# A change to a kernel

A Trainium2 kernel in raw Bass. Each change is traced through the code before it is run; then its result is given, and at the end why.

## The inputs

From the reference program:

~~~python
kernel_name = 'mk_decoder_postln_d1_seqx_r8_e9cbe8'
~~~

The reference program's inputs, by name, type and shape:

~~~text
x: float32 [8, 128, 128]
ctx_1024: float32 [8, 128, 128]
L0_attn_qkv_w: float32 [384, 128]
L0_attn_qkv_b: float32 [384]
L0_attn_proj_w: float32 [128, 128]
L0_attn_proj_b: float32 [128]
L0_attn_rel_emb: float32 [16, 199, 8]
L0_xattn_wq: float32 [128, 128]
L0_xattn_wk: float32 [128, 128]
L0_xattn_wv: float32 [128, 128]
L0_xattn_wo: float32 [128, 128]
L0_ffn_router_w: float32 [64, 128]
L0_ffn_correction_bias: float32 [64]
L0_ffn_up_w: float32 [64, 128, 64]
L0_ffn_down_w: float32 [64, 64, 128]
L0_ffn_shared_up_w: float32 [128, 256]
L0_ffn_shared_down_w: float32 [256, 128]
~~~

## The kernel

This version passes the check below. Parts that the changes do not touch are left out, as marked.

~~~python
from contextlib import ExitStack
import concourse.bass as bass
from concourse import mybir
F32 = mybir.dt.float32
BF16 = mybir.dt.bfloat16
F16 = mybir.dt.float16
F32R = mybir.dt.float32r
ALU = mybir.AluOpType
ACT = mybir.ActivationFunctionType
AX = mybir.AxisListType
NB, L, D = 8, 128, 128
H, HD = 16, 8
NG, GH = 4, 4
MAX_REL = 100
NREL = 2 * MAX_REL - 1
# ... lines 16 to 20 left out
E, TOPK, EG, TOPG = 64, 8, 8, 4
ES = E // EG
IM = 64
NPAIR = E // 2
NSH = 2
# ... lines 26 to 30 left out
NU = NB * NG
STAGES = 2 * NU
LT = 2
LV = LT + 1
M = LV + NG + 1
# ... lines 36 to 41 left out
BACK, TURN, PROJ, TOKENS, USE = 0, 2, 4, 8, 10
NORM = 7
BATCHES = [(range(0, 2), 2), (range(2, 4), 3.5), (range(4, 8), 0.875)]
# ... lines 45 to 50 stand in the diff
PREP_BANKS = [0, 1, 2, 3, 4, 6, 7]
TASKS = (["w_self", "x0", "x1", "q0", "q1", "rel", "k0", "k1", "v0", "v1", "w_cross", "ctx0", "ctx1",
          "vc0", "vc1", "w_router"]
         + [f"bias{n}" for n in range(L // 4)]
         + ["kc0", "kc1"])
def by_vector(task):
    if task.startswith("bias"):
        i = 4 * int(task[4:])
        return i < REL0 or i >= MAX_REL
    return task in ("w_self", "rel", "v0", "v1")
def out_count(task, vector):
    return sum(by_vector(t) == vector for t in TASKS[:TASKS.index(task) + 1])
def piece(n):
# ... lines 64 to 70 stand in the diff
def decoder_layer(nc, x, ctx_in, qkv_w, qkv_b, proj_w, proj_b, rel_emb, wq, wk, wv, wo,
                  router_w, corr, up_w, down_w, sh_up, sh_down, out):
    with ExitStack() as ctx:
        def sb(name, shape, dt=F32):
            return ctx.enter_context(nc.sbuf_tensor(name, shape, dt))
        def sem(name):
            return ctx.enter_context(nc.semaphore(name))
        ps = [ctx.enter_context(nc.psum_tensor(f"bank{n}", [128, 512], F32)) for n in range(8)]
        with ExitStack() as first:
            def sb1(name, shape, dt=F32):
                return first.enter_context(nc.sbuf_tensor(name, shape, dt))
            pos = sb1("pos", [128, H * NB, L])
            k_t = sb1("k_t", [128, NB * L])
            ctx_t = sb1("ctx_t", [128, NB * L])
            w_raw = sb1("w_raw", [128, 4, D])
            wc_raw = sb1("wc_raw", [128, 4, D])
            spread = sb1("spread", [128, 2 * 32 * 128])
        q_spread = spread[:, :].rearrange("p (r i n) -> p r i n", r=2, i=32)
        w_hi = sb("w_hi", [128, 2, E * IM], F32R)
        w_lo = sb("w_lo", [128, 2, E * IM], F32R)
        x2_hi = sb("x2_hi", [128, NB * L], F32R)
        x2_lo = sb("x2_lo", [128, NB * L], F32R)
        sh_hi = sb("sh_hi", [128, 2, NSH * 128], F32R)
        sh_lo = sb("sh_lo", [128, 2, NSH * 128], F32R)
# ... lines 95 to 104 stand in the diff
        unit_hi = sb("unit_hi", [128, R, HT], F32R)
        unit_lo = sb("unit_lo", [128, R, HT], F32R)
        ident = sb("ident", [128, 128])
# ... lines 108 to 115 stand in the diff
        x_tok = sb("x_tok", [128, NB, D])
# ... lines 117 to 123 stand in the diff
        corr_row = sb("corr_row", [128, E])
        shared = sb("shared", [128, 2, NSH * 128])
        w_t = sb("w_t", [128, 4, D])
        wc_t = sb("wc_t", [128, 4, D])
        rw_t = sb("rw_t", [128, E])
# ... lines 129 to 141 stand in the diff
        o_norm = sb("o_norm", [128, 2, D])
        on_t = sb("on_t", [128, 2, D])
        res = sb("res", [128, 2, D])
        stats = sb("stats", [128, 2, 6])
        moments = sb("moments", [128, 2, 2])
        ln_var = sb("ln_var", [128, 2, 1])
# ... lines 148 to 154 stand in the diff
        score = sb("score", [128, HB, E])
        biased = sb("biased", [128, HB, E])
        top_in = sb("top_in", [128, HB, EG, 8])
# ... lines 158 to 181 left out
        loads = ["x0", "x1", "w", "w2", "rel", "rel2", "qkvb", "vb", "pb", "ctx", "c0", "c1", "c2", "c3", "rw", "corr",
                 "sup", "sdn", "piece0", "piece1"]
        ld = {n: sem(f"ld_{n}") for n in loads}
        ident_made = sem("ident_made")
        masks_made = sem("masks_made")
# ... lines 187 to 189 left out
        pool_chain = sem("pool_chain")
        shared_high = sem("shared_high")
# ... lines 192 to 198 stand in the diff
        pv_done = sem("pv_done")
        back_ready = sem("back_ready")
# ... lines 201 to 206 left out
        h_ready = sem("h_ready")
        c_ready = sem("c_ready")
# ... lines 209 to 219 stand in the diff
        pt_out_v = sem("pt_out_v")
        on_ready = sem("on_ready")
# ... lines 222 to 231 left out
        out_a = sem("out_a")
# ... lines 233 to 239 left out
        qc_out = sem("qc_out")
# ... lines 241 to 248 left out
        def bank_of(task):
            return ps[PREP_BANKS[TASKS.index(task) % len(PREP_BANKS)]]
        def wait_split(eng, n):
            eng.wait_ge(w_split_v, min(n + 1, BY_POOL))
            if n >= BY_POOL:
                eng.wait_ge(w_split_p, n + 1 - BY_POOL)
        @block.sync
        def _(sp):
            sp.dma_start(w_raw[:, 0:3, :], qkv_w.rearrange("(c r) d -> r c d", r=128)).then_inc(ld["w"], 16)
            sp.dma_start(w_raw[:, 3, :], proj_w).then_inc(ld["w2"], 16)
# ... lines 259 to 266 stand in the diff
                         rel_v[128:NREL]).then_inc(ld["rel2"], 16)
            sp.dma_start(ctx_tok[:, :, :], ctx_in.rearrange("b i d -> i b d")).then_inc(ld["ctx"], 16)
            sp.dma_start(vb_row[:, :], qkv_b[2 * D:3 * D].partition_broadcast(128)).then_inc(ld["vb"], 16)
            for n, w in enumerate((wq, wk, wv, wo)):
                sp.dma_start(wc_raw[:, n, :], w).then_inc(ld[f"c{n}"], 16)
            sp.dma_start(pb_row[:, :], proj_b.partition_broadcast(128)).then_inc(ld["pb"], 16)
            sp.dma_start(rw_raw[:, :], router_w).then_inc(ld["rw"], 16)
            sp.dma_start(corr_row[:, :], corr.partition_broadcast(128)).then_inc(ld["corr"], 16)
# ... lines 275 to 283 stand in the diff
                if way == 0:
                    sp.dma_start(incoming[:, n % 2, :].rearrange("p (e i) -> p e i", i=IM),
                                 up_w[cols.start // IM:cols.stop // IM].rearrange("e d i -> d e i"))\
                        .then_inc(ld[f"piece{n % 2}"], 16)
                else:
# ... lines 289 to 294 stand in the diff
                             y_out[:, f * HB:(f + 1) * HB, :]).then_inc(stored, 16)
            sp.wait_ge(stored, 32)
        @block.gpsimd
        def _(pool):
            chain = [0]
            def link(ins):
                chain[0] += 1
                ins.then_inc(pool_chain, 1)
                pool.wait_ge(pool_chain, chain[0])
            link(nc.gpsimd.memset(ident[:, :], 0.0))
            nc.gpsimd.affine_select(out=ident[:, :], in_=ident[:, :], compare_op=ALU.not_equal, fill=1.0,
                                    base=0, pattern=[[-1, 128]], channel_multiplier=1).then_inc(ident_made, 1)
# ... lines 307 to 317 stand in the diff
            link(nc.gpsimd.affine_select(out=rel_mask[:, :], in_=rel_mask[:, :], compare_op=ALU.is_ge, fill=-NEG,
# ... lines 319 to 324 stand in the diff
            nc.gpsimd.memset(eps_col[:, :], EPS).then_inc(consts_made, 1)
            nc.gpsimd.memset(gscore[:, :, 8:16], -3.0e38).then_inc(consts_made, 1)
            nc.gpsimd.memset(glist[:, :, TOPG:8], -3.0e38).then_inc(consts_made, 1)
            pool.wait_ge(ld["x0"], 16)
            pool.wait_ge(ld["x1"], 16)
            pool.wait_ge(ld["pb"], 16)
# ... lines 331 to 369 stand in the diff
                    link(nc.gpsimd.memset(some, 0.0))
                    link(nc.gpsimd.affine_select(out=some, in_=some, compare_op=ALU.not_equal, fill=1.0, base=at,
                                                 pattern=[[-2, n], [-1, 2], [0, IM]], channel_multiplier=1))
# ... lines 373 to 378 stand in the diff
                        cols = slice(b * L, (b + 1) * L)
                        pool.wait_ge(xt_out, NB + b + 1)
                        nc.gpsimd.tensor_tensor(x2_lo[:, cols], x2_t[:, cols], x2_hi[:, cols],
                                                ALU.subtract).then_inc(x2_split, 1)
                if k >= 0:
# ... lines 384 to 386 left out
                    nc.gpsimd.tensor_tensor(unit_lo[:, k % R], unit[:, k % 3], unit_hi[:, k % R],
                                            ALU.subtract).then_inc(lo_ready, 1)
        @block.tensor
        def _(pe):
            def start(task):
                n = TASKS.index(task)
                if n >= len(PREP_BANKS):
                    before = TASKS[n - len(PREP_BANKS)]
                    v = by_vector(before)
                    pe.wait_ge(out_v if v else out_a, out_count(before, v))
            def transposes(task, blocks, rows=128):
                start(task)
                for n, src in enumerate(blocks):
                    cols = src.shape[0]
                    last = nc.tensor.transpose(bank_of(task)[:, n * 128:n * 128 + cols], src, ident[0:cols, 0:cols])
                last.then_inc(task_done, 1)
            def project(task, w, src, half):
                start(task)
                nc.tensor.matmul(bank_of(task)[:, :], w, src[:, half * HT:(half + 1) * HT],
                                 start=True, stop=True).then_inc(task_done, 1)
            def values(task, w, src, half):
                start(task)
                for n in range(HB):
                    b = half * HB + n
                    last = nc.tensor.matmul(bank_of(task)[:, n * D:(n + 1) * D], src[:, b * L:(b + 1) * L], w,
                                            start=True, stop=True)
                last.then_inc(task_done, 1)
            pe.wait_ge(ident_made, 1)
# ... lines 415 to 420 stand in the diff
            transposes("x1", [x_tok[:, b, :] for b in range(HB, NB)])
            pe.wait_ge(out_v, out_count("w_self", True))
            pe.wait_ge(out_a, out_count("x0", False))
# ... lines 424 to 432 stand in the diff
            values("v1", w_t[:, 2, :], x_t, 1)
            for n in range(4):
                pe.wait_ge(ld[f"c{n}"], 16)
            transposes("w_cross", [wc_raw[:, n, :] for n in range(4)])
            pe.wait_ge(ld["ctx"], 16)
            transposes("ctx0", [ctx_tok[:, b, :] for b in range(HB)])
            transposes("ctx1", [ctx_tok[:, b, :] for b in range(HB, NB)])
            pe.wait_ge(out_a, out_count("ctx1", False))
            values("vc0", wc_t[:, 2, :], ctx_t, 0)
            values("vc1", wc_t[:, 2, :], ctx_t, 1)
            pe.wait_ge(ld["rw"], 16)
            transposes("w_router", [rw_raw[:, :]])
            pe.wait_ge(out_v, out_count("rel", True))
            for n in range(L // 4):
                start(f"bias{n}")
                if n % 8 == 0:
                    pe.wait_ge(spread_ready, n // 8 + 1)
# ... lines 450 to 454 left out
                last.then_inc(task_done, 1)
            project("kc0", wc_t[:, 1, :], ctx_t, 0)
            project("kc1", wc_t[:, 1, :], ctx_t, 1)
            pe.wait_ge(out_v, sum(by_vector(t) for t in TASKS))
            pe.wait_ge(out_a, sum(not by_vector(t) for t in TASKS) - 2)
# ... lines 460 to 462 left out
            def product(bank, w, act, first, last):
                for n, (a, b) in enumerate(((0, 0), (1, 0), (0, 1))):
                    ins = nc.tensor.matmul(bank, w[a], act[b], start=(first and n == 0), stop=(last and n == 2),
                                           skip_group_check=True)
# ... lines 467 to 491 stand in the diff
            def transpose_probs(U):
                pe.wait_ge(exp_done, U + 1)
                if U >= 1:
                    wait_probs(U - 1)
                for h4 in range(GH):
                    last = nc.tensor.transpose(ps[BP][:, h4 * L:(h4 + 1) * L],
                                               probs[:, U % 3, h4 * L:(h4 + 1) * L], ident[:, :])
                last.then_inc(probst_ready, 1)
            def values_of(U):
                B, g = U // NG, U % NG
                wait_probs(U)
                if g == 0 and B >= 1:
# ... lines 504 to 510 stand in the diff
                pe.wait_ge(ot_out, B + 1)
                if B >= 1:
                    pe.wait_ge(on_ready, B)
                for g in range(NG):
                    last = nc.tensor.transpose(ps[BM][:, g * 128:(g + 1) * 128], o_t[:, B % 2, g * 128:(g + 1) * 128],
                                               ident[:, :])
                last.then_inc(back_ready, 1)
            def turn_outputs(B):
                pe.wait_ge(on_ready, B + 1)
                if B >= 2:
                    pe.wait_ge(xt_out, B - 1)
                if NG * B + M + TURN > CT[0]:
                    pe.wait_ge(ct_out, 1)
                nc.tensor.transpose(ps[BN][:, 0:128], o_norm[:, B % 2, :], ident[:, :]).then_inc(ont_ready, 1)
            def read_tokens(B):
                pe.wait_ge(qc_out, B + 1) if B < NB else pe.wait_ge(logit_exp, B - NB + 1)
# ... lines 527 to 535 left out
            def turn_tokens(B):
# ... lines 537 to 541 left out
                nc.tensor.transpose(ps[BN][:, 0:D], src, ident[:, :]).then_inc(xt_ready, 1)
# ... lines 543 to 554 left out
            def turn_weights(f):
                pe.wait_ge(comb_ready, f + 2)
                pe.wait_ge(ont_out, min((CT[f] - M - TURN) // NG + 1, 2 * NB))
                pe.wait_ge(xt_out, min((CT[f] - M - TOKENS) // NG + 1, 2 * NB))
# ... lines 559 to 603 left out
            def turn_y(f):
                pe.wait_ge(y_out_t, f + 1)
                if f == 0:
                    pe.wait_ge(on_ready, 2 * NB)
# ... lines 608 to 636 left out
        def _(act):
            chain = [0]
            def link(ins):
                chain[0] += 1
                ins.then_inc(a_chain, 1)
                act.wait_ge(a_chain, chain[0])
            act.preload_act_table_set("natural_log_exp_and_others")
            def done(task):
                act.wait_ge(task_done, TASKS.index(task) + 1)
# ... lines 646 to 659 stand in the diff
                nc.scalar.copy(v_aug[:, 1, f * HB:(f + 1) * HB, :, 0:HD].rearrange("p b h d -> p (b h) d"),
                               done(f"vc{f}").rearrange("p (n d) -> p n d", d=HD)).then_inc(out_a, 1)
            nc.scalar.copy(rw_t[:, :], done("w_router")[:, 0:E]).then_inc(out_a, 1)
            for n in range(L // 4):
# ... lines 664 to 669 stand in the diff
            def exps(U):
                act.wait_ge(max_ready, U + 1)
                if U >= 3:
                    act.wait_ge(probst_ready, U - 2)
                for h4 in range(GH):
                    last = nc.scalar.activation(probs[:, U % 3, h4 * L:(h4 + 1) * L],
                                                ps[BS[U % 3]][:, h4 * L:(h4 + 1) * L], ACT.Exp,
                                                bias=neg_max[:, U % 4, h4:h4 + 1])
                last.then_inc(exp_done, 1)
            def probs_out(U):
# ... lines 680 to 682 left out
                nc.scalar.copy(probs_t[:, U % 3, :], ps[BP][:, :]).then_inc(pt_out_a, 1)
            def outputs_out(B):
                act.wait_ge(pv_done, NG * (B + 1))
                if B >= 2:
                    act.wait_ge(back_ready, B - 1)
                nc.scalar.copy(o_t[:, B % 2, :], ps[BO][:, :]).then_inc(ot_out, 1)
            def turned_out(B):
# ... lines 690 to 692 left out
                nc.scalar.copy(on_t[:, B % 2, :], ps[BN][:, 0:128]).then_inc(ont_out, 1)
            def deviation(B):
                act.wait_ge(mom_ready, B + 1)
                link(nc.scalar.activation(ln_var[:, B % 2], moments[:, B % 2, 1:2], ACT.Ln, bias=eps_col[:, :]))
                nc.scalar.activation(rstd[:, B % 2], ln_var[:, B % 2], ACT.Exp, scale=-0.5).then_inc(rstd_ready, 1)
            def tokens_out(B):
# ... lines 699 to 702 left out
                if B == NB:
                    act.wait_ge(task_done, len(TASKS))
                dst = x1_t[:, b % 2, :] if B < NB else x2_t[:, b * L:(b + 1) * L]
                if B >= NB:
                    nc.scalar.copy(x2_hi[:, b * L:(b + 1) * L], ps[BN][:, 0:D])
                nc.scalar.copy(dst, ps[BN][:, 0:D]).then_inc(xt_out, 1)
            def queries_out(B):
# ... lines 710 to 718 stand in the diff
                        act.wait_ge(exp_read, (b - HB) // 2 + 1)
                    nc.scalar.activation(r_exp[:, b % HB, :], ps[BX][:, 0:E], ACT.Exp, scale=-1.0)\
                        .then_inc(logit_exp, 1)
            def weights_out(f):
                act.wait_ge(ct_ready, f + 1)
                nc.scalar.copy(comb_t[:, f * HT:(f + 1) * HT], ps[BN][:, 0:HT // 2].bitcast(F16)).then_inc(ct_out, 1)
            def squares(k):
# ... lines 726 to 730 left out
                nc.scalar.activation(relu_sb[:, :], ps[BH[k % 2]][:, :], ACT.Relu).then_inc(relu_ready, 1)
# ... lines 732 to 735 left out
            def y_copy(f):
# ... lines 737 to 739 left out
                nc.scalar.copy(y_t[:, :], ps[(BO, BN)[f]][:, :]).then_inc(y_out_t, 1)
# ... lines 741 to 767 left out
        def _(dve):
            chain = [0]
            def link(ins):
                chain[0] += 1
                ins.then_inc(v_chain, 1)
                dve.wait_ge(v_chain, chain[0])
# ... lines 774 to 778 left out
                    dve.wait_ge(v_chain, chain[0])
            def done(task):
# ... lines 781 to 794 stand in the diff
                src = q_t[:, 32 * NB * c:32 * NB * (c + 1)].rearrange("p (i b) -> p i b", b=NB)
                for h in range(H):
# ... lines 797 to 805 stand in the diff
                                        vb_row[:, :].rearrange("p (h d) -> p h d", h=H).unsqueeze(1)
                                        .broadcast_to([128, HB, H, HD]), ALU.add).then_inc(out_v, 1)
            def bias_out(n):
                nc.vector.tensor_tensor(pos[:, :, 4 * n:4 * n + 4], done(f"bias{n}").rearrange("p (i r) -> p r i", i=4),
                                        rel_mask[:, 4 * n:4 * n + 4].unsqueeze(1).broadcast_to([128, H * NB, 4]),
                                        ALU.add).then_inc(out_v, 1)
            dve.wait_ge(out_a, out_count("q0", False))
            spread_queries(0)
            dve.wait_ge(ld["vb"], 16)
# ... lines 815 to 832 stand in the diff
                dve.wait_ge(scores_ready, U + 1)
                if U >= 4:
                    dve.wait_ge(exp_done, U - 3)
                nc.vector.tensor_reduce(neg_max[:, U % 4, :], ps[BS[U % 3]][:, :].rearrange("p (h j) -> p h j", h=GH),
                                        AX.X, ALU.max, negate=True).then_inc(max_ready, 1)
            def probs_out(U):
# ... lines 839 to 841 left out
                nc.vector.tensor_copy(probs_t[:, U % 3, :], ps[BP][:, :]).then_inc(pt_out_v, 1)
            def normalise(B):
                dve.wait_ge(back_ready, B + 1)
                if B >= 2:
# ... lines 846 to 854 stand in the diff
                    dve.wait_ge(xb_made, 1)
                base = (x_tok if B < NB else x1_tok)[:, B % NB, :]
                link(nc.vector.tensor_tensor(res[:, B % 2, :], ps[BX][:, 0:D], base, ALU.add))
                link(nc.vector.bn_stats(stats[:, B % 2, :], res[:, B % 2, :]))
                nc.vector.bn_aggr(moments[:, B % 2, :], stats[:, B % 2, :]).then_inc(mom_ready, 1)
            def layer_norm(B):
                dve.wait_ge(rstd_ready, B + 1)
                dst = (x1_tok if B < NB else x2_tok)[:, B % NB, :]
                nc.vector.tensor_scalar(dst, res[:, B % 2, :], moments[:, B % 2, 0:1], rstd[:, B % 2, :],
                                        ALU.subtract, ALU.mult).then_inc(x_norm, 1)
            def route(q, part):
                seqs = BATCHES[q][0]
                size, first = len(seqs), seqs[0] % HB
                all_n = slice(first, first + size)
                settle()
                if part == 0:
                    dve.wait_ge(logit_exp, seqs[-1] + 1)
                    dve.wait_ge(ld["corr"], 16)
# ... lines 873 to 935 left out
            def split_weights(n):
                dve.wait_ge(w_high, n + 1)
                if n == 0:
                    dve.wait_ge(shared_high, 1)
                    nc.vector.tensor_tensor(sh_lo[:, :, :], shared[:, :, :], sh_hi[:, :, :], ALU.subtract)
                way, cols = piece(n)
                nc.vector.tensor_tensor(w_lo[:, way, cols], incoming[:, n % 2], w_hi[:, way, cols],
                                        ALU.subtract).then_inc(w_split_v, 1)
            def units(k):
# ... lines 945 to 948 left out
                if c >= 0:
                    n = f * NPAIR + c
                    dve.wait_ge(c_ready, n + 1)
                    ins = nc.vector.tensor_tensor(unit[:, k % 3], ps[BC[n % 2]][:, :], sq[:, k % 2], ALU.mult)
# ... lines 953 to 974 left out
            def y_norm(f):
                dve.wait_ge(yrstd_ready, f + 1)
                for n in range(HB):
                    last = nc.vector.tensor_scalar(y_out[:, f * HB + n, :], y_res[:, n, :], y_mom[:, n, 0:1],
                                                   y_rstd[:, n:n + 1], ALU.subtract, ALU.mult)
                last.then_inc(y_done, 1)
            for s in range(STEPS):
                k = s - MOE0
                for m, part in ((M + BACK + 1, normalise), (M + PROJ + 1, residual), (M + NORM, layer_norm)):
                    if (s - m) % NG == 0 and 0 <= (s - m) // NG < 2 * NB:
                        part((s - m) // NG)
# ... lines 986 to 990 left out
                    units(k)
                for q, (_, rate) in enumerate(BATCHES):
# ... lines 993 to 1005 stand in the diff
                    y_residual(0, 0)
                if k == CH + LD + 4:
# ... lines 1008 to 1033 left out
~~~

## The check

Each version is built for the chip and then run in the instruction-level simulator with its race detector on. The run must end, and the outputs must be finite and agree with the reference within bounds. A version can fail by a data race, a semaphore race, a deadlock, NaN or inf, wrong values, a read of memory that it has not written, or a refusal by the build. The simulator fills memory that was never written with NaN and refuses most reads of bytes that still belong to an earlier tile.

## Change 1, to the kernel above

~~~diff
--- before.py
+++ after.py
@@ -45,6 +45,9 @@
 ROUTE0 = [NG * (NB + seqs[-1]) + M + USE + 2 for seqs, _ in BATCHES]
 CT = [ROUTE0[1] + 5, ROUTE0[2] + 17]
 BY_POOL = 6
+REPS = 3
+ROWS = REPS * HD
+RING = 2
 REST2 = 2 * NB
 BS, BX, BP, BO, BM, BN = (1, 4, 0), 2, 3, 5, 6, 7
 BH, BC = (0, 1), (3, 4)
@@ -64,7 +67,9 @@
     size = 2 * E * IM // NB
     return n // (NB // 2), slice(n % (NB // 2) * size, (n % (NB // 2) + 1) * size)
 def probs_by_vector(U):
-    return U % (2 if U < NU else 4) == 0
+    return U % 4 != 3 if U < NU else U % 2 == 0
+def head_of(g, h4):
+    return 4 * h4 + g
 def probs_copied(U):
     v = probs_by_vector(U)
     return v, sum(probs_by_vector(n) == v for n in range(U + 1))
@@ -95,10 +100,12 @@
         with ExitStack() as second:
             def sb2(name, shape, dt=F32):
                 return second.enter_context(nc.sbuf_tensor(name, shape, dt))
-            k_bd = sb2("k_bd", [128, 2, 2, GH, L], F32R)
-            q_bd = sb2("q_bd", [128, 2, 2, NG, L], F32R)
-            kc_hi = sb2("kc_hi", [128, NB * L])
             incoming = sb2("incoming", [128, 2, 2 * E * IM // NB])
+            probs = sb2("probs", [128, 3, 512])
+            probs_t = sb2("probs_t", [128, 3, 512])
+            x1_t = sb2("x1_t", [128, 2, L])
+            behind = sb2("behind", [128, 768])
+            k_bd1 = sb2("k_bd1", [128, NG, GH, L], F32R)
         relu_sb = sb("relu_sb", [128, HT])
         sq = sb("sq", [128, 2, HT])
         unit = sb("unit", [128, 3, HT])
@@ -108,8 +115,6 @@
         identb = sb("identb", [128, 128], BF16)
         ident_h = sb("ident_h", [128, 128], F16)
         head_mask = sb("head_mask", [128, H])
-        slot_mask = sb("slot_mask", [128, GH])
-        group_mask = sb("group_mask", [128, NG])
         rel_mask = sb("rel_mask", [128, L])
         causal = sb("causal", [128, L], BF16)
         select = sb("select", [128, NPAIR, 2, IM], F16)
@@ -117,7 +122,10 @@
         ctx_tok = sb("ctx_tok", [128, NB, D])
         rw_raw = sb("rw_raw", [E, D])
         rel_raw = sb("rel_raw", [128, 2, D])
-        qkvb_col = sb("qkvb_col", [128, 3])
+        rel_perm = sb("rel_perm", [128, 2, D])
+        qkvb_raw = sb("qkvb_raw", [2, D])
+        qkvb_perm = sb("qkvb_perm", [2, D])
+        qkvb_col = sb("qkvb_col", [128, 2])
         kb_col = sb("kb_col", [128, 1])
         vb_row = sb("vb_row", [128, D])
         pb_row = sb("pb_row", [128, D])
@@ -129,13 +137,16 @@
         rel_t = sb("rel_t", [128, 2 * L])
         x_t = sb("x_t", [128, NB * L])
         q_t = sb("q_t", [128, NB * L])
-        kc_t = sb("kc_t", [128, NB * L])
+        k_bd0 = sb("k_bd0", [128, NG, GH, L], F32R)
+        q_stk = sb("q_stk", [128, RING, NG, L], F32R)
+        k_bd = (k_bd0, k_bd1)
+        kc_t = k_t
         v_aug = sb("v_aug", [128, 2, NB, H, NV])
         k_hi = sb("k_hi", [128, NB * L])
         q_hi = sb("q_hi", [128, NB * L])
-        qc_t = q_t
-        probs = sb("probs", [128, 3, 512])
-        probs_t = sb("probs_t", [128, 3, 512])
+        q_dram, k_dram, qc_dram, kc_dram = (
+            nc.dram_tensor(f"{n}_dram", (GH, REPS, HD * NG, NB * L), F32, kind="Internal").ap()
+            for n in ("q", "k", "qc", "kc"))
         neg_max = sb("neg_max", [128, 4, GH])
         o_t = sb("o_t", [128, 2, 512])
         rden = sb("rden", [128, 2, H])
@@ -148,7 +159,6 @@
         rstd = sb("rstd", [128, 2, 1])
         eps_col = sb("eps_col", [128, 1])
         x1_tok = x2_tok = x_tok
-        x1_t = sb("x1_t", [128, 2, L])
         x2_t = x_t
         r_exp = sb("r_exp", [128, HB, E])
         r_one = sb("r_one", [128, HB, E])
@@ -192,7 +202,15 @@
         w_high = sem("w_high")
         w_split_p = sem("w_split_p")
         lo_ready = sem("lo_ready")
-        qk_ready = sem("qk_ready")
+        zeroed = sem("zeroed")
+        k_split = sem("k_split")
+        q_split = sem("q_split")
+        qc_split = sem("qc_split")
+        k_kept = sem("k_kept")
+        q_kept = sem("q_kept")
+        qc_kept = [sem(f"qc_kept{n}") for n in range(2)]
+        kc_kept = sem("kc_kept")
+        stack_here = [sem(f"stack_here{r}") for r in range(RING)]
         task_done = sem("task_done")
         scores_ready = sem("scores_ready")
         probst_ready = sem("probst_ready")
@@ -209,11 +227,12 @@
         down_done = sem("down_done")
         y_ready = sem("y_ready")
         yback_ready = sem("yback_ready")
-        heads_split = sem("heads_split")
-        qc_split = sem("qc_split")
         bank_zero = sem("bank_zero")
         out_v = sem("out_v")
-        groups_made = sem("groups_made")
+        heads_made = sem("heads_made")
+        rel_ordered = sem("rel_ordered")
+        bias_ordered = sem("bias_ordered")
+        bias_col = sem("bias_col")
         spread_ready = sem("spread_ready")
         v_chain = sem("v_chain")
         max_ready = sem("max_ready")
@@ -259,8 +278,7 @@
             for f in range(2):
                 sp.dma_start(x_tok[:, f * HB:(f + 1) * HB, :],
                              x[f * HB:(f + 1) * HB].rearrange("b i d -> i b d")).then_inc(ld[f"x{f}"], 16)
-            sp.dma_start(qkvb_col[:, :], qkv_b.rearrange("(c r) -> r c", r=128),
-                         allow_slow_non_contiguous=True).then_inc(ld["qkvb"], 16)
+            sp.dma_start(qkvb_raw[:, :], qkv_b[0:2 * D].rearrange("(c r) -> c r", r=128)).then_inc(ld["qkvb"], 16)
             rel_v = rel_emb.rearrange("h m d -> m h d")
             sp.dma_start(rel_raw[:, 0, :].rearrange("m (h d) -> m h d", h=H), rel_v[0:128]).then_inc(ld["rel"], 16)
             sp.dma_start(rel_raw[0:NREL - 128, 1, :].rearrange("m (h d) -> m h d", h=H),
@@ -275,9 +293,25 @@
             sp.dma_start(shared[:, 0, :], sh_up).then_inc(ld["sup"], 16)
             sp.dma_start(shared[:, 1, :].rearrange("p (c d) -> p c d", c=NSH),
                          sh_down.rearrange("(c i) d -> i c d", c=NSH)).then_inc(ld["sdn"], 16)
-            for n in range(NB):
-                if n == 0:
-                    sp.wait_ge(task_done, TASKS.index(f"bias{L // 4 - 1}") + 1)
+            def keep(store, parts, kept):
+                for part, what in enumerate(parts):
+                    for h4 in range(GH):
+                        sp.dma_start(store[h4, part], what[32 * h4:32 * (h4 + 1), :]).then_inc(kept, 16)
+            def gather(B):
+                b, r = B % NB, B % RING
+                cols = slice(b * L, (b + 1) * L)
+                if B >= RING:
+                    sp.wait_ge(scores_ready, NG * (B - RING + 1))
+                queries, keys = (q_dram, k_dram) if B < NB else (qc_dram, kc_dram)
+                for h4 in range(GH):
+                    rows = slice(32 * h4, 32 * h4 + ROWS)
+                    sp.dma_start(k_bd[r][rows, :, h4, :].bitcast(F32),
+                                 keys[h4, :, :, cols].rearrange("s (d g) t -> (s d) g t", g=NG))\
+                        .then_inc(stack_here[r], 16)
+                    sp.dma_start(q_stk[rows, r].bitcast(F32),
+                                 queries[h4, :, :, cols].rearrange("s (d g) t -> (s d) g t", g=NG))\
+                        .then_inc(stack_here[r], 16)
+            def load_piece(n):
                 if n >= 2:
                     wait_split(sp, n - 2)
                 way, cols = piece(n)
@@ -289,6 +323,35 @@
                     sp.dma_start(incoming[:, n % 2, :].rearrange("p (c d) -> p c d", d=D),
                                  down_w.rearrange("(c e) i d -> (e i) c d", e=2)[:, cols.start // D:cols.stop // D])\
                         .then_inc(ld[f"piece{n % 2}"], 16)
+            sp.wait_ge(k_split, 2)
+            keep(k_dram, (k_hi, k_hi, k_t), k_kept)
+            sp.wait_ge(q_split, 2)
+            keep(q_dram, (q_hi, q_t, q_hi), q_kept)
+            sp.wait_ge(k_kept, 16 * REPS * GH)
+            sp.wait_ge(q_kept, 16 * REPS * GH)
+            sp.wait_ge(zeroed, 2)
+            gather(0)
+            sp.wait_ge(zeroed, 3)
+            gather(1)
+            load_piece(0)
+            load_piece(1)
+            for B in range(RING, 2 * NB):
+                if B == 3:
+                    sp.wait_ge(k_split, 4)
+                    keep(kc_dram, (k_hi, k_hi, kc_t), kc_kept)
+                if B == NB:
+                    sp.wait_ge(kc_kept, 16 * REPS * GH)
+                if B >= NB:
+                    sp.wait_ge(qc_kept[B % 2], 16 * REPS * ((B - NB) // 2 + 1))
+                gather(B)
+                if 0 <= B - 6 < NB:
+                    b = B - 6
+                    sp.wait_ge(qc_split, 2 * (b + 1))
+                    cols = slice(b * L, (b + 1) * L)
+                    for part, what in enumerate((q_hi, q_t, q_hi)):
+                        sp.dma_start(qc_dram[:, part, :, cols], what[:, cols]).then_inc(qc_kept[b % 2], 16)
+                if 2 <= B - 7 < NB:
+                    load_piece(B - 7)
             for f in range(2):
                 sp.wait_ge(y_done, f + 1)
                 sp.dma_start(out[f * HB:(f + 1) * HB].rearrange("b i d -> i b d"),
@@ -307,11 +370,6 @@
             pool.wait_ge(ident_made, 1)
             nc.gpsimd.tensor_copy(identb[:, :], ident[:, :]).then_inc(pads_made, 1)
             nc.gpsimd.tensor_copy(ident_h[:, :], ident[:, :]).then_inc(pads_made, 1)
-            link(nc.gpsimd.memset(head_mask[:, :], 1.0))
-            link(nc.gpsimd.affine_select(out=head_mask[:, :], in_=head_mask[:, :], compare_op=ALU.is_ge, fill=0.0,
-                                         base=0, pattern=[[-HD, H]], channel_multiplier=1))
-            nc.gpsimd.affine_select(out=head_mask[:, :], in_=head_mask[:, :], compare_op=ALU.is_ge, fill=0.0,
-                                    base=HD - 1, pattern=[[HD, H]], channel_multiplier=-1).then_inc(masks_made, 1)
             nc.gpsimd.memset(rel_t[:, :], 0.0).then_inc(pads_made, 1)
             nc.gpsimd.memset(v_aug[:, :, :, :, HD:NV], 1.0).then_inc(pads_made, 1)
             link(nc.gpsimd.memset(rel_mask[:, :], 0.0))
@@ -319,6 +377,8 @@
                                          base=MAX_REL - 1, pattern=[[1, L]], channel_multiplier=-1))
             nc.gpsimd.affine_select(out=rel_mask[:, :], in_=rel_mask[:, :], compare_op=ALU.is_ge, fill=-NEG,
                                     base=MAX_REL - 1, pattern=[[-1, L]], channel_multiplier=1).then_inc(masks_made, 1)
+            nc.gpsimd.memset(k_bd0[:, :, :, :].bitcast(F32), 0.0).then_inc(zeroed, 1)
+            nc.gpsimd.memset(q_stk[:, :, :, :].bitcast(F32), 0.0).then_inc(zeroed, 1)
             link(nc.gpsimd.memset(causal[:, :], 0.0))
             nc.gpsimd.affine_select(out=causal[:, :], in_=causal[:, :], compare_op=ALU.is_ge, fill=CAUSAL,
                                     base=0, pattern=[[-1, L]], channel_multiplier=1).then_inc(consts_made, 1)
@@ -331,39 +391,22 @@
             pool.wait_ge(task_done, TASKS.index("x1") + 1)
             nc.gpsimd.tensor_tensor(x_tok[:, :, :], x_tok[:, :, :],
                                     pb_row[:, :].unsqueeze(1).broadcast_to([128, NB, D]), ALU.add).then_inc(xb_made, 1)
+            pool.wait_ge(out_a, out_count("k1", False))
+            nc.gpsimd.tensor_copy(k_hi[:, :].bitcast(F32R), k_t[:, :]).then_inc(k_split, 1)
+            pool.wait_ge(k_split, 1)
+            nc.gpsimd.tensor_tensor(k_t[:, :], k_t[:, :], k_hi[:, :], ALU.subtract).then_inc(k_split, 1)
+            pool.wait_ge(spread_ready, 4)
+            nc.gpsimd.tensor_copy(q_hi[:, :].bitcast(F32R), q_t[:, :]).then_inc(q_split, 1)
+            pool.wait_ge(q_split, 1)
+            nc.gpsimd.tensor_tensor(q_t[:, :], q_t[:, :], q_hi[:, :], ALU.subtract).then_inc(q_split, 1)
+            pool.wait_ge(task_done, TASKS.index(f"bias{L // 4 - 1}") + 1)
+            nc.gpsimd.memset(k_bd1[:, :, :, :].bitcast(F32), 0.0).then_inc(zeroed, 1)
+            pool.wait_ge(out_a, sum(not by_vector(t) for t in TASKS))
+            pool.wait_ge(k_kept, 16 * REPS * GH)
+            nc.gpsimd.tensor_copy(k_hi[:, :].bitcast(F32R), kc_t[:, :]).then_inc(k_split, 1)
+            pool.wait_ge(k_split, 3)
+            nc.gpsimd.tensor_tensor(kc_t[:, :], kc_t[:, :], k_hi[:, :], ALU.subtract).then_inc(k_split, 1)
             for B in range(2 * NB):
-                b, r = B % NB, B % 2
-                cols = slice(b * L, (b + 1) * L)
-                if B >= 2:
-                    pool.wait_ge(scores_ready, 4 * (B - 1))
-                if B == 0:
-                    pool.wait_ge(groups_made, 2)
-                    pool.wait_ge(task_done, TASKS.index(f"bias{L * 3 // 16 - 1}") + 1)
-                if B in (0, NB):
-                    pool.wait_ge(heads_split, 2 if B == 0 else 3)
-                for part, keys in enumerate((k_hi if B < NB else kc_hi, k_t if B < NB else kc_t)):
-                    nc.gpsimd.tensor_tensor(k_bd[:, part, r], keys[:, cols].unsqueeze(1).broadcast_to([128, GH, L]),
-                                            slot_mask[:, :].unsqueeze(2).broadcast_to([128, GH, L]),
-                                            ALU.mult).then_inc(qk_ready, 1)
-                if B >= NB:
-                    pool.wait_ge(qc_split, b + 1)
-                for part, queries in enumerate((q_hi, q_t)):
-                    nc.gpsimd.tensor_tensor(q_bd[:, part, r], queries[:, cols].unsqueeze(1).broadcast_to([128, NG, L]),
-                                            group_mask[:, :].unsqueeze(2).broadcast_to([128, NG, L]),
-                                            ALU.mult).then_inc(qk_ready, 1)
-                if B >= NB:
-                    if b == 0:
-                        pool.wait_ge(ld["sup"], 16)
-                        pool.wait_ge(ld["sdn"], 16)
-                        pool.wait_ge(scores_ready, NU)
-                        nc.gpsimd.tensor_copy(sh_hi[:, :, :], shared[:, :, :]).then_inc(shared_high, 1)
-                    way, cols = piece(b)
-                    pool.wait_ge(ld[f"piece{b % 2}"], 16 * (b // 2 + 1))
-                    nc.gpsimd.tensor_copy(w_hi[:, way, cols], incoming[:, b % 2]).then_inc(w_high, 1)
-                    if b >= BY_POOL:
-                        pool.wait_ge(w_high, b + 1)
-                        nc.gpsimd.tensor_tensor(w_lo[:, way, cols], incoming[:, b % 2], w_hi[:, way, cols],
-                                                ALU.subtract).then_inc(w_split_p, 1)
                 if B < NB:
                     n = NPAIR // NB
                     some, at = select[:, B * n:(B + 1) * n], -2 * B * n
@@ -373,6 +416,29 @@
                     nc.gpsimd.affine_select(out=some, in_=some, compare_op=ALU.not_equal, fill=1.0 / LO,
                                             base=at - E, pattern=[[-2, n], [-1, 2], [0, IM]],
                                             channel_multiplier=1).then_inc(consts_made, 1)
+                if 0 <= B - 5 < NB:
+                    b = B - 5
+                    cols = slice(b * L, (b + 1) * L)
+                    pool.wait_ge(qc_out, b + 1)
+                    nc.gpsimd.tensor_copy(q_hi[:, cols].bitcast(F32R), q_t[:, cols]).then_inc(qc_split, 1)
+                    pool.wait_ge(qc_split, 2 * b + 1)
+                    nc.gpsimd.tensor_tensor(q_t[:, cols], q_t[:, cols], q_hi[:, cols], ALU.subtract)\
+                        .then_inc(qc_split, 1)
+                if B >= NB:
+                    b = B - NB
+                    if b == 0:
+                        pool.wait_ge(ld["sup"], 16)
+                        pool.wait_ge(ld["sdn"], 16)
+                        pool.wait_ge(scores_ready, NU)
+                        pool.wait_ge(kc_kept, 16 * REPS * GH)
+                        nc.gpsimd.tensor_copy(sh_hi[:, :, :], shared[:, :, :]).then_inc(shared_high, 1)
+                    way, cols = piece(b)
+                    pool.wait_ge(ld[f"piece{b % 2}"], 16 * (b // 2 + 1))
+                    nc.gpsimd.tensor_copy(w_hi[:, way, cols], incoming[:, b % 2]).then_inc(w_high, 1)
+                    if b >= BY_POOL:
+                        pool.wait_ge(w_high, b + 1)
+                        nc.gpsimd.tensor_tensor(w_lo[:, way, cols], incoming[:, b % 2], w_hi[:, way, cols],
+                                                ALU.subtract).then_inc(w_split_p, 1)
             for k in range(-1, 2 * CH):
                 if k in (-1, REST2):
                     for b in range(0 if k < 0 else HB, HB if k < 0 else NB):
@@ -415,6 +481,8 @@
             pe.wait_ge(ld["w"], 16)
             pe.wait_ge(ld["w2"], 16)
             transposes("w_self", [w_raw[:, n, :] for n in range(4)])
+            pe.wait_ge(bias_ordered, 1)
+            nc.tensor.transpose(ps[5][:, 0:2], qkvb_perm[:, :], ident[0:2, 0:2]).then_inc(bias_col, 1)
             pe.wait_ge(ld["x0"], 16)
             transposes("x0", [x_tok[:, b, :] for b in range(HB)])
             pe.wait_ge(ld["x1"], 16)
@@ -424,9 +492,8 @@
             project("q0", w_t[:, 0, :], x_t, 0)
             pe.wait_ge(out_a, out_count("x1", False))
             project("q1", w_t[:, 0, :], x_t, 1)
-            pe.wait_ge(ld["rel"], 16)
-            pe.wait_ge(ld["rel2"], 16)
-            transposes("rel", [rel_raw[:, 0, :], rel_raw[0:NREL - 128, 1, :]])
+            pe.wait_ge(rel_ordered, 1)
+            transposes("rel", [rel_perm[:, 0, :], rel_perm[0:NREL - 128, 1, :]])
             project("k0", w_t[:, 1, :], x_t, 0)
             project("k1", w_t[:, 1, :], x_t, 1)
             values("v0", w_t[:, 2, :], x_t, 0)
@@ -467,25 +534,24 @@
                 return ins
             def scores(U):
                 B, g = U // NG, U % NG
-                b, r, bank = B % NB, B % 2, ps[BS[U % 3]]
+                b, r, bank = B % NB, B % RING, ps[BS[U % 3]]
                 if U == 2:
                     pe.wait_ge(out_a, sum(not by_vector(t) for t in TASKS))
                 if U >= 3:
                     pe.wait_ge(exp_done, U - 2)
                 if g == 0:
-                    pe.wait_ge(qk_ready, 4 * (B + 1))
+                    pe.wait_ge(stack_here[r], 16 * 2 * GH * (B // RING + 1))
                 if U < NU:
                     for h4 in range(GH):
-                        row = (g * GH + h4) * NB + b
+                        row = head_of(g, h4) * NB + b
                         nc.tensor.matmul(bank[:, h4 * L:(h4 + 1) * L], pos[:, row, :], ident[:, :],
                                          start=(h4 == 0), stop=False, is_transpose=True, skip_group_check=True)
                 else:
                     nc.tensor.matmul(bank[:, :].rearrange("p (h j) -> p h j", h=GH), identb[:, :],
                                      causal[:, :].unsqueeze(1).broadcast_to([128, GH, L]), start=True, stop=False,
                                      skip_group_check=True)
-                last = product(bank[:, :], [q_bd[:, n, r, g, :] for n in range(2)],
-                               [k_bd[:, n, r].rearrange("p h j -> p (h j)") for n in range(2)], False, True)
-                last.then_inc(scores_ready, 1)
+                nc.tensor.matmul(bank[:, :], q_stk[:, r, g, :], k_bd[r][:, g].rearrange("p h j -> p (h j)"),
+                                 start=False, stop=True, skip_group_check=True).then_inc(scores_ready, 1)
             def wait_probs(U):
                 v, n = probs_copied(U)
                 pe.wait_ge(pt_out_v if v else pt_out_a, n)
@@ -504,7 +570,7 @@
                     pe.wait_ge(ot_out, B)
                 for h4 in range(GH):
                     last = nc.tensor.matmul(ps[BO][32 * h4:32 * h4 + NV, g * L:(g + 1) * L],
-                                            v_aug[:, B // NB, B % NB, g * GH + h4, :],
+                                            v_aug[:, B // NB, B % NB, head_of(g, h4), :],
                                             probs_t[:, U % 3, h4 * L:(h4 + 1) * L], start=True, stop=True)
                 last.then_inc(pv_done, 1)
             def back(B):
@@ -646,14 +712,19 @@
                 return bank_of(task)[:, :]
             nc.scalar.copy(x_t[:, 0:HT], done("x0")).then_inc(out_a, 1)
             nc.scalar.copy(x_t[:, HT:], done("x1")).then_inc(out_a, 1)
-            act.wait_ge(ld["qkvb"], 16)
+            act.wait_ge(bias_col, 1)
+            link(nc.scalar.copy(qkvb_col[:, :], ps[5][:, 0:2]))
             nc.scalar.activation(q_t[:, 0:HT], done("q0"), ACT.Identity, bias=qkvb_col[:, 0:1]).then_inc(out_a, 1)
             nc.scalar.activation(q_t[:, HT:], done("q1"), ACT.Identity, bias=qkvb_col[:, 0:1]).then_inc(out_a, 1)
             link(nc.scalar.mul(kb_col[:, :], qkvb_col[:, 1:2], SCALE))
             for f in range(2):
                 nc.scalar.activation(k_t[:, f * HT:(f + 1) * HT], done(f"k{f}"), ACT.Identity, bias=kb_col[:, :],
                                      scale=SCALE).then_inc(out_a, 1)
-            nc.scalar.copy(wc_t[:, :, :].rearrange("p c d -> p (c d)"), done("w_cross")).then_inc(out_a, 1)
+            for c in range(2):
+                nc.scalar.copy(wc_t[:, c, :].rearrange("p (h d g) -> p h d g", h=GH, g=NG),
+                               done("w_cross")[:, c * D:(c + 1) * D].rearrange("p (h g d) -> p h d g", h=GH, g=NG))
+            nc.scalar.copy(wc_t[:, 2:4, :].rearrange("p c d -> p (c d)"), done("w_cross")[:, 2 * D:4 * D])\
+                .then_inc(out_a, 1)
             nc.scalar.copy(ctx_t[:, 0:HT], done("ctx0")).then_inc(out_a, 1)
             nc.scalar.copy(ctx_t[:, HT:], done("ctx1")).then_inc(out_a, 1)
             for f in range(2):
@@ -664,6 +735,7 @@
                 if not by_vector(f"bias{n}"):
                     nc.scalar.copy(pos[:, :, 4 * n:4 * n + 4],
                                    done(f"bias{n}").rearrange("p (i r) -> p r i", i=4)).then_inc(out_a, 1)
+            act.wait_ge(k_kept, 16 * REPS * GH)
             nc.scalar.mul(kc_t[:, 0:HT], done("kc0"), SCALE).then_inc(out_a, 1)
             nc.scalar.mul(kc_t[:, HT:], done("kc1"), SCALE).then_inc(out_a, 1)
             act.wait_ge(consts_made, 4)
@@ -710,9 +782,9 @@
                 b = B % NB
                 if B < NB:
                     act.wait_ge(q_ready, b + 1)
-                    act.wait_ge(qk_ready, 4 * (b + 1))
-                    nc.scalar.activation(q_hi[:, b * L:(b + 1) * L].bitcast(F32R), ps[BX][:, 0:L], ACT.Identity)
-                    nc.scalar.copy(qc_t[:, b * L:(b + 1) * L], ps[BX][:, 0:L]).then_inc(qc_out, 1)
+                    if b == 0:
+                        act.wait_ge(q_kept, 16 * REPS * GH)
+                    nc.scalar.copy(q_t[:, b * L:(b + 1) * L], ps[BX][:, 0:L]).then_inc(qc_out, 1)
                 else:
                     act.wait_ge(logit_ready, b + 1)
                     if b in (HB, HB + 2):
@@ -781,14 +853,30 @@
                 dve.wait_ge(task_done, TASKS.index(task) + 1)
                 return bank_of(task)[:, :]
             nc.vector.memset(ps[BO][:, :], 0.0).then_inc(bank_zero, 1)
-            dve.wait_ge(masks_made, 1)
-            nc.vector.tensor_reduce(slot_mask[:, :], head_mask[:, :].rearrange("p (g h) -> p h g", g=NG),
-                                    AX.X, ALU.add).then_inc(groups_made, 1)
-            nc.vector.tensor_reduce(group_mask[:, :], head_mask[:, :].rearrange("p (g h) -> p g h", g=NG),
-                                    AX.X, ALU.add).then_inc(groups_made, 1)
-            nc.vector.tensor_copy(w_t[:, :, :].rearrange("p c d -> p (c d)"), done("w_self")).then_inc(out_v, 1)
+            dve.wait_ge(ident_made, 1)
+            nc.vector.tensor_reduce(head_mask[:, :].rearrange("p (h g) -> p h g", g=NG),
+                                    ident[:, :].rearrange("p (h d g) -> p h g d", h=GH, g=NG),
+                                    AX.X, ALU.add).then_inc(heads_made, 1)
+            dve.wait_ge(ld["qkvb"], 16)
+            nc.vector.tensor_copy(qkvb_perm[:, :].rearrange("p (h d g) -> p h d g", h=GH, g=NG),
+                                  qkvb_raw[:, :].rearrange("p (h g d) -> p h d g", h=GH, g=NG))\
+                .then_inc(bias_ordered, 1)
+            for c in range(2):
+                nc.vector.tensor_copy(w_t[:, c, :].rearrange("p (h d g) -> p h d g", h=GH, g=NG),
+                                      done("w_self")[:, c * D:(c + 1) * D]
+                                      .rearrange("p (h g d) -> p h d g", h=GH, g=NG))
+            nc.vector.tensor_copy(w_t[:, 2:4, :].rearrange("p c d -> p (c d)"), done("w_self")[:, 2 * D:4 * D])\
+                .then_inc(out_v, 1)
+            dve.wait_ge(ld["rel"], 16)
+            nc.vector.tensor_copy(rel_perm[:, 0, :].rearrange("p (h d g) -> p h d g", h=GH, g=NG),
+                                  rel_raw[:, 0, :].rearrange("p (h g d) -> p h d g", h=GH, g=NG))
+            dve.wait_ge(ld["rel2"], 16)
+            nc.vector.tensor_copy(rel_perm[0:NREL - 128, 1, :].rearrange("p (h d g) -> p h d g", h=GH, g=NG),
+                                  rel_raw[0:NREL - 128, 1, :].rearrange("p (h g d) -> p h d g", h=GH, g=NG))\
+                .then_inc(rel_ordered, 1)
             dve.wait_ge(pads_made, 3)
             nc.vector.tensor_copy(rel_t[:, REL0:REL0 + NREL], done("rel")[:, 0:NREL]).then_inc(out_v, 1)
+            dve.wait_ge(heads_made, 1)
             def spread_queries(c):
                 if c >= 2:
                     dve.wait_ge(task_done, TASKS.index(f"bias{8 * (c - 1) - 1}") + 1)
@@ -797,9 +885,6 @@
                     last = nc.vector.tensor_scalar(q_spread[:, c % 2, :, h * NB:(h + 1) * NB], src,
                                                    head_mask[:, h:h + 1], None, ALU.mult)
                 last.then_inc(spread_ready, 1)
-            def split_heads(hi, t, cols):
-                link(nc.vector.tensor_copy(hi[:, cols].bitcast(F32R), t[:, cols]))
-                return nc.vector.tensor_tensor(t[:, cols], t[:, cols], hi[:, cols], ALU.subtract)
             def values_out(half):
                 nc.vector.tensor_tensor(v_aug[:, 0, half * HB:(half + 1) * HB, :, 0:HD],
                                         done(f"v{half}").rearrange("p (b h d) -> p b h d", b=HB, h=H),
@@ -815,18 +900,12 @@
             values_out(0)
             values_out(1)
             spread_queries(1)
-            dve.wait_ge(masks_made, 2)
+            dve.wait_ge(masks_made, 1)
             for n in range(L // 4):
                 if n == 7:
                     dve.wait_ge(out_a, out_count("q1", False))
                 if n in (7, 16):
                     spread_queries(2 + (n > 8))
-                if n == 10:
-                    dve.wait_ge(out_a, out_count("k1", False))
-                    split_heads(k_hi, k_t, slice(0, NB * L)).then_inc(heads_split, 1)
-                if n == 17:
-                    dve.wait_ge(spread_ready, 4)
-                    split_heads(q_hi, q_t, slice(0, NB * L)).then_inc(heads_split, 1)
                 if by_vector(f"bias{n}"):
                     bias_out(n)
             def maxima(U):
@@ -846,9 +925,10 @@
                     dve.wait_ge(ont_ready, B - 1)
                 o = ps[BM][:, :].rearrange("p (h c) -> p h c", h=H)
                 link(nc.vector.reciprocal(rden[:, B % 2, :], o[:, :, HD]))
-                nc.vector.tensor_tensor(o_norm[:, B % 2, :].rearrange("p (h d) -> p h d", h=H), o[:, :, 0:HD],
-                                        rden[:, B % 2, :].unsqueeze(2).broadcast_to([128, H, HD]), ALU.mult)\
-                    .then_inc(on_ready, 1)
+                nc.vector.tensor_tensor(o_norm[:, B % 2, :].rearrange("p (h g d) -> p g h d", h=GH, g=NG),
+                                        o[:, :, 0:HD].rearrange("p (g h) d -> p g h d", g=NG),
+                                        rden[:, B % 2, :].rearrange("p (g h) -> p g h", g=NG).unsqueeze(3)
+                                        .broadcast_to([128, NG, GH, HD]), ALU.mult).then_inc(on_ready, 1)
             def residual(B):
                 dve.wait_ge(proj_ready, B + 1)
                 if B == 0:
@@ -993,13 +1073,6 @@
                     for part in range(PARTS):
                         if s - ROUTE0[q] == int(part / rate):
                             route(q, part)
-                if s == 2:
-                    split_heads(kc_hi, kc_t, slice(0, NB * L)).then_inc(heads_split, 1)
-                if (s - M - USE - 3) % NG == 0 and 0 <= (s - M - USE - 3) // NG < NB:
-                    b = (s - M - USE - 3) // NG
-                    dve.wait_ge(qc_out, b + 1)
-                    nc.vector.tensor_tensor(q_t[:, b * L:(b + 1) * L], q_t[:, b * L:(b + 1) * L],
-                                            q_hi[:, b * L:(b + 1) * L], ALU.subtract).then_inc(qc_split, 1)
                 if (s - NG * NB - 2) % NG == 0 and 0 <= (s - NG * NB - 2) // NG < BY_POOL:
                     split_weights((s - NG * NB - 2) // NG)
                 if k == CH + LD + 3:
~~~

### Trace

1. Diff in order.
 - Constants: `REPS = 3`, `ROWS` 24, `RING = 2`; new `probs_by_vector`; `head_of(g, h4) = 4*h4+g`.
 - Memory: `second` becomes incoming, probs, probs_t, x1_t, behind, k_bd1. New `rel_perm`, `qkvb_raw`, `qkvb_perm`, `k_bd0`, `q_stk`; `kc_t = k_t`; four DRAM tensors.
 - Semaphores: `zeroed`, `k_split`, `q_split`, `qc_split`, `*_kept`, `stack_here`, `heads_made`, `rel_ordered`, `bias_ordered`, `bias_col`.
 - sync: `keep`, `gather`, `load_piece` and their loop.
 - gpsimd: hi/lo splits and zero fills instead of block-diagonal products.
 - tensor: bias transpose into `ps[5]`, permuted rel, one matmul per score bank.
 - scalar and vector: permuting copies, `head_mask` by reduction, new head order in `normalise`.

2. Space. `first` holds 64+4+4+2+2+32 = 108 KiB per partition. The later tiles lie over it: w_hi and w_lo on `pos`, x2_hi on `k_t`, x2_lo on `ctx_t`, sh_hi/sh_lo on w_raw/wc_raw, then `second` on `spread`. New `second` is 8+6+6+1+3+8 = 32 KiB, the size of `spread`. Could k_bd1 (24..32 KiB) reach `ident`? `ident` is live together with `spread` in the passing code, so it cannot start before 32 KiB there. No overlap. Persistent tiles lose about 17 KiB and gain 14.

3. `kc_t = k_t` in memory that becomes x2_hi. Scalar writes kc_t after `act.wait_ge(k_kept, 16 * REPS * GH)`: 12 DMAs, 192, matching. Pool rewrites k_hi after the same wait and `out_a` complete. x2_hi is first written by `tokens_out(8)`, which follows cross scores of sequence 0, which need `gather(8)`, issued after `sp.wait_ge(kc_kept, 192)`. Ordered.

4. `spread` overlays. k_bd1 is zeroed after `task_done` of the last bias; pieces 0 and 1 load after `zeroed >= 3`. probs is written only after `max_ready`, thus after a score matmul that PE issues behind every bias task; the Trainium skill (TensorE) says matmuls complete in program order. Closed.

5. `incoming` now lies under relu_sb, sq and unit[0], where MoE writes early. Can Relu at k=0 hit pieces 6 or 7, which Pool still reads? Pool computes `x2_lo` for k=-1 after its whole B loop, and only then increments `x2_split`. The up product takes x2_lo as an operand, so PE needs those increments before the first `h_ready`, and Relu follows it. PE's exact wait line is left out; the dependence is on data that precede the change. DVE's reads of pieces 4 and 5 end before pieces 6 and 7 load (`wait_split(sp, n - 2)`).

6. Head order. `"p (h g d) -> p h d g"` into `"p (h d g)"` puts head 4h+g, element d at row 32h+4d+g. The mask sums `ident` over d at the same index; rel, q, k and biases use the same order, so the bias contraction is consistent. v stays natural and is read at `head_of(g, h4)`. BM columns are ordered (g, h4, c); `normalise` maps `"p (g h) d"` to `"p (h g d)"`. Correct; wo needs no permutation.

7. Stacked product. `"s (d g) t -> (s d) g t"`: the s stride is 32 rows, d stride 4 rows, 8·4 = 32, so the merge is legal. Rows 32h4..32h4+23 receive it; the other eight and the off-diagonal blocks keep zeros. k parts (hi, hi, lo) times q parts (hi, lo, hi) give hi·hi + hi·lo + lo·hi, the former three terms. The low part enters F32R unrounded by DMA; its rounding is second order. The DMA sides are both F32 by bitcast, so no cast arises on the HWDGE queue. The Trainium skill does not say whether a builder objects to raw data in an F32R operand.

8. Semaphore counts. Each gather issues 8 DMAs: 128, and PE waits `16 * 2 * GH * (B // RING + 1)`: B=0 → 128, B=7 → 512, B=15 → 1024. The next gather on a ring slot waits `scores_ready >= 4*(B-1)`, after PE has consumed the previous total, so no early increments mix. qc_kept alternates: b=0 issued at B=6 and awaited at B=8 as 48; b=2 issued after that; B=14 expects 192 from b=0,2,4,6. Full totals only, as the Trainium skill (DMA) demands.

9. Deadlock. Startup: Pool k_split needs `k1`; SP keeps k; Pool q_split needs `spread_ready` 4, which DVE reaches at n=16 without Pool's splits; Scalar's kc copies need k_kept and the `kc0` and `kc1` tasks; `gather(1)` needs the last bias. No cycle. B=6: SP waits qc_split for b=0, produced near step 18..20, while scores up to step 27 are already fed. Pool iteration 8 waits `scores_ready` 32; gather(7) precedes it on SP and needs only qc_split b=0 from Pool iteration 5. B=9: `load_piece(2)` waits for DVE's split 0 at step 34, with gathers 8 and 9 issued. B=14: `load_piece(7)` needs split 5 at step 54; sequence 14 is gathered, feeding to step 59. Progress holds.

10. q_t and q_hi reuse. DVE reads q_t until `spread_ready` 4, awaited by Pool before its in-place subtraction. `queries_out(0)` waits all of q_kept before overwriting, and Pool writes q_hi after `qc_out`. Pool's second step waits `2*b + 1`, covering the Q7 core caution.

11. Bank 5. DVE zeroes it, then later increments `bias_ordered`; PE writes columns 0:2; Scalar reads after `bias_col` and `link` orders qkvb_col. Those columns are no longer zero in unused rows, but values are finite and land at c >= 9 after `back`, which `normalise` does not read. PV comes much later. Rows used get `start=True`.

12. Waits left behind. `masks_made` now has one increment and DVE waits 1. `pads_made` is unchanged. `heads_made` precedes the scalar reads of head_mask. Permuting APs have three free dims. `probs_by_vector` is counted through `probs_copied`, which follows the new rule; parts of `probs_out` are left out.

13. Operand shapes. `qc_dram[:, part, :, cols]` is [4, 32, 128] against `what[:, cols]` [128, 128]: equal element counts and the same row-major order, with the partition still dim 0. The Trainium skill (DMA) chooses as many engines as the largest k ≤ 16 that divides both sides' slowest dims, so unequal dims are expressible; whether the builder accepts them is not stated. This is the main residual risk.

14. Weighing. No race, cycle or wrong index was found. The riskiest new access is relu_sb and sq over `incoming`, closed by Pool's `.then_inc(x2_split, 1)` behind its piece loop. A refusal over the mixed-shape DMA or raw F32R data is possible but unsupported. The forecast is a pass.

Verdict before the run: it passes the check (chance of passing: 77 in 100).

### Result

The version passed the check. It also gave the right result on a Trainium2 chip.

## Why change 1 passed

A near version failed with a semaphore race:

~~~text
SemaphoreRace: SP (I-195) waits for semaphore $136 qc_kept >= 48, which can be met by SP (I-177) (incremented it to 16), SP (I-178) (incremented it to 32), SP (I-179) (incremented it to 48) and also by SP (I-190) (incremented it to 64), SP (I-191) (incremented it to 80), SP (I-192) (incremented it to 96): on hardware the wait may pass after either.
~~~

From that version to this one:

~~~diff
--- before.py
+++ after.py
@@ -209,5 +209,5 @@
         k_kept = sem("k_kept")
         q_kept = sem("q_kept")
-        qc_kept = sem("qc_kept")
+        qc_kept = [sem(f"qc_kept{n}") for n in range(2)]
         kc_kept = sem("kc_kept")
         stack_here = [sem(f"stack_here{r}") for r in range(RING)]
@@ -343,5 +343,5 @@
                     sp.wait_ge(kc_kept, 16 * REPS * GH)
                 if B >= NB:
-                    sp.wait_ge(qc_kept, 16 * REPS * (B - NB + 1))
+                    sp.wait_ge(qc_kept[B % 2], 16 * REPS * ((B - NB) // 2 + 1))
                 gather(B)
                 if 0 <= B - 6 < NB:
@@ -350,5 +350,5 @@
                     cols = slice(b * L, (b + 1) * L)
                     for part, what in enumerate((q_hi, q_t, q_hi)):
-                        sp.dma_start(qc_dram[:, part, :, cols], what[:, cols]).then_inc(qc_kept, 16)
+                        sp.dma_start(qc_dram[:, part, :, cols], what[:, cols]).then_inc(qc_kept[b % 2], 16)
                 if 2 <= B - 7 < NB:
                     load_piece(B - 7)
~~~

The weakest place is the hand-over of cross queries through `qc_dram`. SP stores sequence b at B = b+6 and gathers it at B = b+8, so at B = 8 the stores of b = 0 and b = 1 are both issued.

In the near version both sets of three DMAs increment one `qc_kept`. The message says that the wait for 48 can be met by I-177 to I-179 or by I-190 to I-192: as the first six increments of `qc_kept` on SP, these are the stores of b = 0 and b = 1. The gather could then read rows of b = 0 not yet written.

Here `.then_inc(qc_kept[b % 2], 16)` parts them. B = 8 waits `qc_kept[0]` at 16·3·1 = 48, and only b = 0 has incremented it. The store of b = 2 goes to the same semaphore, but follows that wait on SP. At B = 14 the wait is 16·3·4 = 192, from b = 0, 2, 4 and 6; B = 15 likewise from b = 1, 3, 5 and 7.

The deciding rule is in the message: a wait on DMA increments must not be one that two different sets of them can meet. The Trainium skill (DMA) advises one semaphore per in-flight slot, because DMAs finish independently of issue order.

The trace in hindsight. The forecast was right. Step 8 decided it: it found the alternation of `qc_kept` and that b = 2 is issued after the wait of B = 8; its values 128, 512, 1024, 48 and 192 recount correctly.

The run settles the builder doubts of steps 7 and 13, raw bits in an F32R operand and unequal DMA dims. Step 5 rests on PE's unprinted wait. It tests only `incoming`: `unit` also lies over `probs`, and `unit_hi` or `unit_lo` over `probs_t` and `k_bd1`. Those overlaps went untested, and `R` and the step where MoE begins are left out; the simulator reported no race there. Step 12 leaves parts of `probs_out` open.

To carry over. When a change sends data through DRAM with several DMA stores in flight ahead of the gather, list every store issued before each wait, and check that none but the awaited ones increments that semaphore, unless its increments are ordered after those that the wait counts.
